# A change to a kernel

A Trainium2 kernel in raw Bass. Each change is traced through the code before it is run; then its result is given, and at the end why.

## The inputs

The reference program's inputs, by name, type and shape:

~~~text
x: float32 [6250, 96]
src: int32 [200000]
dst: int32 [200000]
edge_attr_96: float32 [200000, 96]
L0_gnn_W: float32 [96, 96]
L0_gnn_att_src: float32 [96]
L0_gnn_att_dst: float32 [96]
L0_gnn_bias: float32 [96]
L1_gnn_W_pre: float32 [96, 96]
L1_gnn_b_pre: float32 [96]
L1_gnn_W1: float32 [96, 96]
L1_gnn_b1: float32 [96]
L1_gnn_W2: float32 [96, 96]
L1_gnn_b2: float32 [96]
~~~

## The kernel

This version passes the check below. Parts that the changes do not touch are left out, as marked.

~~~python
from contextlib import ExitStack
import concourse.bass as bass
from concourse import mybir
FP32 = mybir.dt.float32
INT32 = mybir.dt.int32
ALU = mybir.AluOpType
ACT = mybir.ActivationFunctionType
AX = mybir.AxisListType
P = 128
TILES = 8
SLOTS = 5
RING = 3
WIN = 72
FAR = 2.0 ** 50
NEG = -1e30
SLOPE = 0.2
EPS = 1e-5
CB = 4
def gnn(nc, x, src, dst, edge_attr, w0, att_src, att_dst, bias0, w_pre, b_pre, w1, b1, w2, b2, out):
    N, D = x.shape
    E = src.shape[0]
    GE = P * TILES
    GROUPS = -(-E // GE)
    ROUNDS = (GROUPS - 1) // SLOTS
    LAST = GROUPS - 1
    LAST_E = E - LAST * GE
    LAST_T = next(t for t in range(1, TILES + 1) if LAST_E % t == 0 and LAST_E // t <= P)
    assert LAST == ROUNDS * SLOTS
    D1 = D + 1
    D2 = D + 2
    CN = CB * P
    CHUNKS = -(-N // CN)
    LAST_N = N - (CHUNKS - 1) * CN
    assert LAST_N <= P and CHUNKS % RING == 1
    FULL = N // P
    NP = CHUNKS * CN
    assert NP >= N + WIN
    TG = GROUPS // 2
    assert GROUPS == 2 * TG and TG <= P
    MB = 3
    MN = MB * P
    MCHUNKS = -(-(FULL + 1 - CB) // MB)
    REST_B = FULL + 1 - MCHUNKS * MB
    assert 1 <= REST_B <= CB
    STORED = 16 * (MCHUNKS + 2 + (REST_B > 1))
    DUE = 16
    assert MCHUNKS < DUE
    MAXW = -(-(N - 1) // WIN)
    BITS = N.bit_length()
    ctx = ExitStack()
    with ctx:
        def sb(name, shape, dt=FP32):
            return ctx.enter_context(nc.sbuf_tensor(name, shape, dt))
        def sem(name):
            return ctx.enter_context(nc.semaphore(name))
        def sems(name, n):
            return [sem(f"{name}{i}") for i in range(n)]
        table0 = nc.dram_tensor("table0", (N, D2), FP32, kind="Internal").ap()
        table1 = nc.dram_tensor("table1", (N, D), FP32, kind="Internal").ap()
        iota = sb("iota", [P, NP], mybir.dt.int16)
        adst = sb("adst", [P, NP])
        peak = sb("peak", [P, NP])
# ... lines 63 to 66 left out
        rows = sb("rows", [P, SLOTS, TILES * D2])
        attr = sb("attr", [P, SLOTS, TILES * D])
        onehot = sb("onehot", [P, SLOTS, TILES * WIN])
        other = sb("other", [P, TILES * WIN])
        score = sb("score", [P, TILES * WIN])
        top = sb("top", [P, WIN])
        top_col = sb("top_col", [WIN, 1])
        top_diag = sb("top_diag", [WIN, WIN])
        cand = sb("cand", [P, WIN])
        newp = sb("newp", [P, WIN])
        drop = sb("drop", [D1, WIN])
# ... lines 78 to 114 left out
        high = sb("high", [TG, 2])
        steps_i = sb("steps_i", [TG, MAXW], INT32)
        more = sb("more", [TG, 2, MAXW])
        extra = sb("extra", [TG, 2])
        line = sb("line", [1, 2, GROUPS])
        upto = sb("upto", [1, GROUPS])
        run = sb("run", [1, GROUPS])
        win_tab = sb("win_tab", [1, 3, GROUPS + 1], INT32)
        group_no = sb("group_no", [TG, 2], INT32)
        chunk_end = sb("chunk_end", [TG, MCHUNKS], INT32)
        begun = sb("begun", [TG, MCHUNKS, 2])
        begun_col = sb("begun_col", [2 * MCHUNKS, 1])
        since = sb("since", [1, MCHUNKS])
        ready = onehot[0:1, :, :].rearrange("p s n -> p (s n)")[:, 0:ROUNDS * MCHUNKS]\
            .rearrange("p (r c) -> p r c", c=MCHUNKS)
        ready_n = sb("ready_n", [1, ROUNDS + 2])
        due_tab = sb("due_tab", [1, ROUNDS + 1], INT32)
        bank = [ctx.enter_context(nc.psum_tensor(f"bank{i}", [P, 512], FP32)) for i in range(8)]
        parts = [(0, 2), (2, 4), (4, 8), (8, CHUNKS - 1)]
        s_x = sems("s_x", len(parts) + 1)
        s_w0 = sem("s_w0")
        s_w = sem("s_w")
        s_dsts = sem("s_dsts")
        s_const = sem("s_const")
        s_fill = sem("s_fill")
        s_prep = sem("s_prep")
        s_prepc = sem("s_prepc")
        s_line = sem("s_line")
        s_begun = sem("s_begun")
        s_since = sem("s_since")
        s_tab0 = sem("s_tab0")
        s_tab = sem("s_tab")
        s_mark = sem("s_mark")
# ... lines 148 to 184 left out
        class Edge:
            def __init__(self, n):
                self.src = sems(f"e{n}_src", SLOTS)
                self.dst = sems(f"e{n}_dst", SLOTS)
                self.attr = sems(f"e{n}_attr", SLOTS)
                self.rows = sems(f"e{n}_rows", SLOTS)
                self.go = sem(f"e{n}_go")
                self.free = sem(f"e{n}_free")
                self.pad = sem(f"e{n}_pad")
                self.acc = sem(f"e{n}_acc")
                self.v = sem(f"e{n}_v")
        class Top:
            def __init__(self, n):
                self.top = sem(f"{n}_top")
                self.topt = sem(f"{n}_topt")
                self.away = sem(f"{n}_away")
                self.diag = sem(f"{n}_diag")
                self.topb = sem(f"{n}_topb")
                self.score = sem(f"{n}_score")
                self.w = sem(f"{n}_w")
        e0, e1 = Edge(0), Edge(1)
        t0, tx = Top("t0"), Top("tx")
        x0_acc, x1_acc = sem("x0_acc"), sem("x1_acc")
        x0_v, x1_v = sem("x0_v"), sem("x1_v")
        e0_far = sem("e0_far")
        e1_hot, e1_msg, x1_hot = sem("e1_hot"), sem("e1_msg"), sem("x1_hot")
        p_top, px_top = bank[0][0:WIN, 0:P], bank[3][0:WIN, 0:P]
        p_topb, px_topb = bank[1][:, 0:WIN], bank[4][:, 0:WIN]
        p_acc0, px_acc0 = bank[2][0:D1, 0:WIN], bank[5][0:D1, 0:WIN]
        p_node, p_node2 = bank[6], bank[7]
        p_line = bank[7][0:1, 0:2 * GROUPS]
        p_begun = bank[7][0:2 * MCHUNKS, 2 * GROUPS:2 * GROUPS + TG]
        p_since = bank[7][0:1, 0:2 * MCHUNKS]
        p_acc1, px_acc1 = [bank[i][0:D, 0:WIN] for i in range(SLOTS)], bank[5][0:D, 0:WIN]
        assert SLOTS <= 5
        def by_tile(t):
            return t.rearrange("p (j n) -> p j n", j=TILES)
        def rows0(u):
            return rows[:, u, :].rearrange("p (j d) -> p j d", j=TILES)
        def rows1(u):
            return rows[:, u, 0:TILES * D].rearrange("p (j d) -> p j d", j=TILES)
        def over_tiles(t):
            return t[:, None, :].broadcast_to([P, TILES, WIN])
        def over_window(t):
            return t[:, :, None].broadcast_to([P, TILES, WIN])
        def by_block(t, w=D):
            return t[:, 0:CB * w].rearrange("p (b d) -> p b d", d=w)
        def columns(c):
            return bass.ds(c * CN, CN)
        def groups(eng, body, after_round=None):
            with eng.Fori(0, ROUNDS) as it:
                for u in range(SLOTS):
                    body(it * SLOTS + u, it, u)
                if after_round:
                    after_round(it)
            return body(LAST, ROUNDS, 0)
        due_regs = {}
        def due(eng, k, body):
            packed = eng.value_load(due_tab[0:1, bass.ds(k, 1)], min_val=0, max_val=(MCHUNKS + 1) * DUE)
            with eng.If((packed & (DUE - 1)) > 0):
                if eng not in due_regs:
                    due_regs[eng] = eng.alloc_register("due"), eng.alloc_register("chunk")
                n_reg, chunk_reg = due_regs[eng]
                eng.reg_alu(n_reg, packed, DUE - 1, ALU.bitwise_and)
                eng.reg_alu(chunk_reg, packed, DUE.bit_length() - 1, ALU.logical_shift_right)
                with eng.Fori(0, eng.snap(n_reg, min_val=0, max_val=MCHUNKS)):
                    body(eng.snap(chunk_reg, min_val=0, max_val=MCHUNKS - 1))
                    eng.reg_add(chunk_reg, chunk_reg, 1)
        def rest(eng, body):
            due(eng, ROUNDS, body)
            body(MCHUNKS, REST_B)
        def nodes(c, blocks):
            return bass.ds(c * MN, blocks * P)
        def chunks(eng, *stages, enter=None):
            most = max(lead for lead, _ in stages)
            rounds = (CHUNKS - most) // RING
            def peeled(t):
                for lead, body in stages:
                    c = t + lead
                    if 0 <= c < CHUNKS:
                        body(c, c % RING, c // RING)
# ... lines 266 to 273 left out
            for t in range(rounds * RING, CHUNKS):
                peeled(t)
        def gathered(g, it):
            return 16 * (TILES * it + (LAST_T if g is LAST else TILES))
        class Steps:
            def __init__(self, eng, s, base, most):
                self.eng, self.s, self.base, self.n, self.most = eng, s, base, 0, most
            def step(self, ins):
                self.n += 1
                assert self.n <= self.most
                ins.then_inc(self.s, 1)
            def wait(self, n=None):
                self.eng.wait_ge(self.s, self.base + (n or self.n))
            def link(self, ins):
                self.step(ins)
                self.wait()
            def done(self):
                assert self.n == self.most
        block = ctx.enter_context(nc.Block())
        @block.sync
        def _(sp):
# ... lines 295 to 307 left out
            def store_table():
                with sp.Fori(0, CHUNKS - 1) as c:
                    sp.wait_ge(a_row, c + 1)
                    sp.dma_start(table0[bass.ds(c * CN, CN), :].rearrange("(b p) d -> p b d", p=P),
                                 x1[:, bass.ds(c * CB, CB), :]).then_inc(a_st, 16)
                sp.wait_ge(a_row, CHUNKS)
                sp.dma_start(table0[(CHUNKS - 1) * CN:N, :], x1[0:LAST_N, (CHUNKS - 1) * CB, :]).then_inc(a_st, 16)
# ... lines 315 to 332 left out
            groups(sp, load_edges(e0, False))
            sp.wait_ge(e0.free, GROUPS + SLOTS)
            groups(sp, load_edges(e1, True))
        @block.gpsimd
        def _(pool):
# ... lines 338 to 342 left out
            pool.iota(chunk_end[:, :], pattern=[[MN, MCHUNKS]], base=MN, channel_multiplier=0)
            pool.iota(steps_i[:, :], pattern=[[WIN, MAXW]], base=WIN, channel_multiplier=0).then_inc(s_const, 1)
            pool.iota(iota[:, :], pattern=[[1, NP]], base=0, channel_multiplier=0).then_inc(s_const, 1)
            pool.wait_ge(s_const, 4)
            pool.memset(acc[D:D1, :], 1.0).then_inc(s_const, 1)
            def gather(e, table, width):
                def body(g, it, u):
                    pool.wait_ge(e.src[u], 16 * (it + 1))
                    pool.sem_inc(e.go, 1)
                    for j in range(LAST_T if g is LAST else TILES):
                        pool.indirect_dma_start(rows[:, u, j * width:(j + 1) * width], None, table,
                                                bass.IndirectOffsetOnAxis(ap=src_i[:, u, j:j + 1], axis=0))\
                            .then_inc(e.rows[u], 16)
                return body
            pool.wait_ge(a_st, 16 * CHUNKS)
# ... lines 358 to 361 left out
        def _(act):
# ... lines 363 to 373 left out
            act.dma_start(w_prex[0:D, :], w_pre).then_inc(s_w, 16)
            act.dma_start(w_prex[D:D1, :], b_pre.rearrange("(a d) -> a d", a=1)).then_inc(s_w, 16)
            act.dma_start(w1s[:, :], w1).then_inc(s_w, 16)
            act.dma_start(w2s[:, :], w2).then_inc(s_w, 16)
            act.dma_start(b1s[:, :], b1.rearrange("(d a) -> d a", a=1)).then_inc(s_w, 16)
            act.dma_start(b2s[:, :], b2.rearrange("(d a) -> d a", a=1)).then_inc(s_w, 16)
            act.dma_start(w0x[D:D1, 0:D], bias0.rearrange("(a d) -> a d", a=1)).then_inc(s_w, 16)
            def turned(c, u, r):
                act.wait_ge(a_t, c + 1)
                act.activation(acc[0:D, columns(c)], bank[6][0:D, :], ACT.Copy).then_inc(a_tc, 1)
            def columns0(c, u, r):
                act.wait_ge(a_col, c + 1)
                act.activation(adst[:, columns(c)], bank[u][:, :], ACT.Copy)
                act.activation(zcol[:, u, :], bank[3 + u][:, :], ACT.Copy, scale=SLOPE).then_inc(a_colc, 1)
            act.sem_inc(a_tc, 1)
            chunks(act, (1, turned), (0, columns0))
            def away(g, it, u):
                first = act.value_load(win_tab[0:1, 0, bass.ds(g, 1)], min_val=0, max_val=(MAXW + 1) << BITS)
                act.reg_alu(act_lo, first, (1 << BITS) - 1, ALU.bitwise_and)
                lo = act.snap(act_lo, min_val=0, max_val=N - 1)
                act.wait_ge(e0.dst[u], 16 * (it + 1))
                act.activation(far_dst[:, u, :], dst_i[:, u, :], ACT.Copy, scale=-FAR).then_inc(e0_far, 1)
                act.wait_ge(e0_far, g + 1)
                for j in range(TILES):
                    last = act.activation(by_tile(onehot[:, u, :])[:, j, :], iota[:, bass.ds(lo, WIN)], ACT.Square,
                                          scale=FAR, bias=far_dst[:, u, j:j + 1])
                last.then_inc(t0.away, 1)
            act_lo = act.alloc_register("window")
            def weights(g, it, u):
                if g is not LAST and u > 0:
                    away(g + 1, it + (u + 1) // SLOTS, (u + 1) % SLOTS)
                act.wait_ge(t0.score, g + 1)
                act.activation(fade[:, u, :], drop[:, :], ACT.Exp)
                act.activation(onehot[:, u, :], score[:, :], ACT.Exp).then_inc(t0.w, 1)
                further = act.value_load(win_tab[0:1, 1, bass.ds(g, 1)], min_val=0, max_val=MAXW)
                with act.If(further > 0):
                    before = act.value_load(win_tab[0:1, 2, bass.ds(g, 1)], min_val=0, max_val=GROUPS * MAXW)
                    with act.Fori(0, further) as k:
                        act.wait_ge(tx.score, before + k + 1)
                        act.activation(fade_x[:, :], drop[:, :], ACT.Exp)
                        act.activation(onehot_x[:, :], score[:, :], ACT.Exp).then_inc(tx.w, 1)
                if g is not LAST and u == SLOTS - 1:
                    with act.If(it < ROUNDS - 1):
                        away(g + 2, it + 1, 1)
            act.wait_ge(s_tab, 2)
            def middle(c, blocks=MB):
                act.wait_ge(m_rden, c + 1)
                for b in range(blocks):
                    last = act.activation(rowu[:, 0, b * D:(b + 1) * D], p_node[:, b * D1:b * D1 + D], ACT.Tanh,
                                          scale=rden[:, 0, b:b + 1])
                last.then_inc(m_th, 1)
                act.wait_ge(m_var, c + 1)
                act.activation(var[:, 1, 0:blocks], var[:, 0, 0:blocks], ACT.Sqrt).then_inc(m_dev, 1)
                act.wait_ge(m_x1t, c + 1)
                act.activation(colw[0:D, 0, 0:blocks * P], p_node2[0:D, 0:blocks * P], ACT.Copy)
                act.activation(acc[0:D, nodes(c, blocks)], p_node2[0:D, 0:blocks * P], ACT.Copy).then_inc(m_colw, 1)
                act.wait_ge(m_h, c + 1)
                act.wait_ge(m_st, 16 * (c + 1))
                act.activation(rowt[:, 0, 0:blocks * D], p_node2[:, 0:blocks * D], ACT.Gelu).then_inc(m_g, 1)
                act.wait_ge(m_g, c + 1)
                store(table1, c, blocks, m_st)
                act.activation(x1[:, bass.ds(c * MB, blocks), 0:D], by_block(xs[:, 0, :])[:, 0:blocks, :], ACT.Copy)\
                    .then_inc(m_kept, 1)
            def store(dram, c, blocks, stored):
                if c is not MCHUNKS:
                    act.dma_start(dram[bass.ds(c * MN, MN), :].rearrange("(b p) d -> p b d", p=P),
                                  by_block(rowt[:, 0, :])[:, 0:MB, :]).then_inc(stored, 16)
                    return
                full = blocks - 1
                if full:
                    act.dma_start(dram[c * MN:FULL * P, :].rearrange("(b p) d -> p b d", p=P),
                                  by_block(rowt[:, 0, :])[:, 0:full, :]).then_inc(stored, 16)
                act.dma_start(dram[FULL * P:N, :], by_block(rowt[:, 0, :])[0:N - FULL * P, full, :]).then_inc(stored, 16)
            act.sem_inc(t0.w, 1)
            act.sem_inc(m_st, 16)
            act.sem_inc(f_st, 16)
            away(0, 0, 0)
            away(1, 0, 1)
            groups(act, weights, lambda it: due(act, it, middle))
            rest(act, middle)
            def final(c, blocks=MB):
                act.wait_ge(f_y1, c + 1)
                act.activation(colw[0:D, 0, 0:blocks * P], p_node[0:D, 0:blocks * P], ACT.Gelu, bias=b1s[:, 0:1])\
                    .then_inc(f_g1, 1)
                act.wait_ge(f_y2, c + 1)
                act.activation(colv[0:D, 0, 0:blocks * P], p_node2[0:D, 0:blocks * P], ACT.Gelu, bias=b2s[:, 0:1])\
                    .then_inc(f_g2, 1)
                act.wait_ge(f_st, 16 * (c + 1))
                act.wait_ge(f_var, c + 1)
                act.activation(var[:, 1, 0:blocks], var[:, 0, 0:blocks], ACT.Sqrt).then_inc(f_dev, 1)
                act.wait_ge(f_o, c + 1)
                store(out, c, blocks, f_st)
# ... lines 466 to 470 left out
        def _(pe):
            pe.wait_ge(s_w0, 16 * 3)
            pe.wait_ge(s_const, 2)
            pe.wait_ge(s_fill, 2)
            pe.transpose(bank[7][0:D, 0:D], w0x[0:D, 0:D], ident[0:D, 0:D]).then_inc(s_prep, 1)
            pe.wait_ge(s_prepc, 1)
            pe.matmul(bank[7][0:D, 128:130], w0t[:, :], att[:, :], start=True, stop=True).then_inc(s_prep, 1)
            pe.wait_ge(s_prepc, 2)
            pe.matmul(bank[7][:, 256:256 + D], att_wide[:, :], w0t[:, :], start=True, stop=True).then_inc(s_prep, 1)
            pe.wait_ge(s_prepc, 3)
            def turn(c, u, r):
                pe.wait_ge(a_x, c + 1)
                pe.wait_ge(a_tc, c + 1)
                for b in range(CB):
                    last = pe.transpose(bank[6][0:D, b * P:(b + 1) * P], xs[:, u, b * D:(b + 1) * D], ident[:, :])
                last.then_inc(a_t, 1)
            def by_column(c, u, r):
                xt = acc[0:D, columns(c)]
                pe.wait_ge(a_tc, c + 2)
                pe.wait_ge(a_peak, c + 1)
                pe.matmul(bank[u][:, :], w0dst[:, :], xt, start=True, stop=True)
                pe.matmul(bank[3 + u][:, :], w0both[:, :], xt, start=True, stop=True).then_inc(a_col, 1)
            chunks(pe, (1, turn), (0, by_column))
            pe.wait_ge(s_tab0, 1)
# ... lines 495 to 503 left out
            pe.wait_ge(a_peak, CHUNKS + RING)
            pe.matmul(p_acc0, zeros[:, 0:D1], zeros[:, 0:WIN], start=True, stop=True).then_inc(e0.acc, 1)
            pe.wait_ge(s_tab, 2)
            def spread_top(t, top_t, topb, n):
                pe.wait_ge(t.top, n)
                pe.transpose(top_t, top[:, :], ident[:, :]).then_inc(t.topt, 1)
                pe.wait_ge(t.diag, n)
                pe.matmul(topb, ones[0:WIN, :], top_diag[:, :], start=True, stop=True).then_inc(t.topb, 1)
            def window_sum(total, weights, u, tiles):
                for j in tiles:
                    last = pe.matmul(total, rows0(u)[:, j, 0:D1], by_tile(weights)[:, j, :],
                                     start=j == 0, stop=j == TILES - 1)
                return last
            def attend(g, it, u):
                further = pe.value_load(win_tab[0:1, 1, bass.ds(g, 1)], min_val=0, max_val=MAXW)
                with pe.If(further > 0):
                    before = pe.value_load(win_tab[0:1, 2, bass.ds(g, 1)], min_val=0, max_val=GROUPS * MAXW)
                    with pe.Fori(0, further) as k:
                        spread_top(tx, px_top, px_topb, before + k + 1)
                        pe.wait_ge(tx.w, before + k + 1)
                        window_sum(px_acc0, onehot_x[:, :], u, range(TILES)).then_inc(x0_acc, 1)
                pe.wait_ge(t0.w, g + 2)
                pe.wait_ge(e0.free, g + SLOTS)
                window_sum(p_acc0, onehot[:, u, :], u, range(TILES // 2))
                if g is not LAST and u == SLOTS - 1:
                    due(pe, it, middle)
                if g is not LAST:
                    spread_top(t0, p_top, p_topb, g + 2)
                window_sum(p_acc0, onehot[:, u, :], u, range(TILES // 2, TILES)).then_inc(e0.acc, 1)
            def middle(c, blocks=MB):
                pe.wait_ge(m_col, c + 1)
                for b in range(blocks):
                    last = pe.matmul(p_node[:, b * D1:(b + 1) * D1], colv[:, 0, b * P:(b + 1) * P], w0x[:, :],
                                     start=True, stop=True)
                last.then_inc(m_t, 1)
                pe.wait_ge(m_x1, c + 1)
                for b in range(blocks):
# ... lines 541 to 552 left out
            def window1(total, hot, u, counted):
                for j in range(TILES):
                    last = pe.matmul(total, rows1(u)[:, j, :], by_tile(hot)[:, j, :],
                                     start=j == 0, stop=j == TILES - 1)
                last.then_inc(counted, 1)
            def gather_sum(g, it, u):
                pe.wait_ge(e1_hot, g + 1)
                pe.wait_ge(e1_msg, g + 1)
                window1(p_acc1[u], onehot[:, u, :], u, e1.acc)
                further = pe.value_load(win_tab[0:1, 1, bass.ds(g, 1)], min_val=0, max_val=MAXW)
                with pe.If(further > 0):
                    before = pe.value_load(win_tab[0:1, 2, bass.ds(g, 1)], min_val=0, max_val=GROUPS * MAXW)
                    with pe.Fori(0, further) as k:
                        pe.wait_ge(x1_hot, before + k + 1)
                        window1(px_acc1, onehot_x[:, :], u, x1_acc)
            def final(c, blocks=MB):
                pe.wait_ge(f_go, c + 1)
                pe.matmul(p_node[0:D, 0:blocks * P], w1s[:, :], acc[0:D, nodes(c, blocks)], start=True, stop=True)\
                    .then_inc(f_y1, 1)
                pe.wait_ge(f_g1, c + 1)
                pe.matmul(p_node2[0:D, 0:blocks * P], w2s[:, :], colw[0:D, 0, 0:blocks * P], start=True, stop=True)\
                    .then_inc(f_y2, 1)
                pe.wait_ge(f_s, c + 1)
                for b in range(blocks):
                    last = pe.transpose(p_node[:, b * D:(b + 1) * D], colv[0:D, 0, b * P:(b + 1) * P],
                                        ident[0:D, 0:D])
                last.then_inc(f_t, 1)
# ... lines 580 to 582 left out
        def _(v):
# ... lines 584 to 594 left out
            v.memset(w0x[D:D1, D:D1], 1.0)
            v.memset(w0x[0:D, D:D1], 0.0).then_inc(s_fill, 1)
            v.wait_ge(s_fill, 2)
            v.wait_ge(s_w0, 16 * 3)
            v.tensor_scalar(att_wide[:, :], ones[0:D, :], att[:, 0:1], None, ALU.mult)
            v.wait_ge(s_prep, 1)
            v.tensor_copy(w0t[:, :], bank[7][0:D, 0:D]).then_inc(s_prepc, 1)
            v.wait_ge(s_prep, 2)
            v.tensor_copy(w0att[:, :], bank[7][0:D, 128:130]).then_inc(s_prepc, 1)
            v.wait_ge(s_prepc, 2)
            v.tensor_scalar(w0dst[:, :], ones[0:D, :], w0att[:, 1:2], None, ALU.mult)
            v.tensor_scalar(w0both[:, :], ones[0:D, :], w0att[:, 0:1], w0att[:, 1:2], ALU.mult, ALU.add)
            v.wait_ge(s_prep, 3)
            v.tensor_copy(w0src[:, :], bank[7][:, 256:256 + D]).then_inc(s_prepc, 1)
            v.wait_ge(s_prepc, 3)
            def rows_made(c, u, r):
                v.wait_ge(a_in, c + 1)
                chunk = x1[:, bass.ds(c * CB, CB), :]
                v.tensor_tensor(by_block(rowu[:, u, :]), chunk[:, :, 0:D],
                                w0src[:, None, :].broadcast_to([P, CB, D]), ALU.mult).then_inc(a_v, 1)
                v.wait_ge(a_v, c + 1)
                v.tensor_reduce(chunk[:, :, D1], by_block(rowu[:, u, :]), AX.X, ALU.add).then_inc(a_row, 1)
            def spans():
                v.wait_ge(s_dsts, 64)
                v.wait_ge(s_const, 3)
                v.tensor_reduce(low[:, :], dsts[:, :, :], AX.X, ALU.min)
                v.tensor_reduce(high[:, :], dsts[:, :, :], AX.X, ALU.max).then_inc(s_v, 1)
                v.wait_ge(s_v, 1)
                v.tensor_tensor(high[:, :], high[:, :], low[:, :], ALU.subtract).then_inc(s_v, 1)
                v.wait_ge(s_v, 2)
                v.tensor_tensor(more[:, :, :], high[:, :, None].broadcast_to([TG, 2, MAXW]),
                                steps_i[:, None, :].broadcast_to([TG, 2, MAXW]), ALU.is_ge).then_inc(s_v, 1)
                v.tensor_tensor(begun[:, :, :], low[:, None, :].broadcast_to([TG, MCHUNKS, 2]),
                                chunk_end[:, :, None].broadcast_to([TG, MCHUNKS, 2]), ALU.is_lt).then_inc(s_v, 1)
                v.wait_ge(s_v, 4)
                v.tensor_tensor(begun[:, :, :], begun[:, :, :], group_no[:, None, :].broadcast_to([TG, MCHUNKS, 2]),
                                ALU.mult)
                v.tensor_reduce(extra[:, :], more[:, :, :], AX.X, ALU.add).then_inc(s_tab0, 1)
            def stage(c, u, r):
                v.tensor_copy(by_block(xs[:, u, :]), x1[:, bass.ds(c * CB, CB), 0:D]).then_inc(a_x, 1)
            def peaks(c, u, r):
                v.wait_ge(a_colc, c + 1)
                v.tensor_tensor(peak[:, columns(c)], bank[3 + u][:, :], zcol[:, u, :], ALU.max).then_inc(a_peak, 1)
            chunks(v, (8, rows_made), (2, stage), (0, peaks), enter=spans)
            v.wait_ge(s_line, 1)
# ... lines 640 to 643 left out
            v.scalar_tensor_tensor(win_tab[:, 0, 0:GROUPS], line[:, 1, :], float(1 << BITS), line[:, 0, :], ALU.mult, ALU.add)
            v.tensor_tensor_scan(upto[:, :], run[:, :], line[:, 1, :], 0.0, ALU.mult, ALU.add).then_inc(s_v, 1)
            v.wait_ge(s_v, 5)
            v.tensor_tensor(win_tab[:, 2, 0:GROUPS], upto[:, :], line[:, 1, :], ALU.subtract).then_inc(s_tab, 1)
            v.wait_ge(s_since, 1)
            v.wait_ge(s_const, 5)
            v.tensor_reduce(since[:, :], p_since.rearrange("p (c k) -> p c k", k=2), AX.X, ALU.max).then_inc(s_v, 1)
            v.wait_ge(s_v, 6)
            v.tensor_tensor(ready[:, :, :], since[:, None, :].broadcast_to([1, ROUNDS, MCHUNKS]),
# ... lines 653 to 656 left out
            v.wait_ge(s_v, 7)
            v.tensor_reduce(ready_n[:, 1:ROUNDS + 1], ready[:, :, :], AX.X, ALU.add).then_inc(s_v, 1)
            v.wait_ge(s_v, 8)
            v.scalar_tensor_tensor(due_tab[:, :], ready_n[:, 0:ROUNDS + 1], DUE - 1.0, ready_n[:, 1:ROUNDS + 2],
                                   ALU.mult, ALU.add).then_inc(s_tab, 1)
            v.wait_ge(s_tab, 2)
            v.wait_ge(a_peak, CHUNKS + RING)
            prev_reg = v.alloc_register("prev_window")
            now_reg = v.alloc_register("window")
            at_reg = v.alloc_register("at_window")
            def load_window(g):
                return v.value_load(win_tab[0:1, 0, bass.ds(g, 1)], min_val=0, max_val=(MAXW + 1) << BITS)
            windows = {}
            def set_window(before, now, u):
                if u == 0:
                    v.reg_mov(prev_reg, before)
                    v.reg_mov(now_reg, now)
                else:
                    windows["before"], windows["now"] = before, now
            def window(u, name):
                if u == 0:
                    windows["before"] = v.snap(prev_reg, min_val=0, max_val=N - 1)
                    windows["now"] = v.snap(now_reg, min_val=0, max_val=(MAXW + 1) << BITS)
                now = windows["now"]
                lo_reg, further_reg = v.alloc_register(f"lo_{name}"), v.alloc_register(f"further_{name}")
                v.reg_alu(lo_reg, now, (1 << BITS) - 1, ALU.bitwise_and)
                v.reg_alu(further_reg, now, BITS, ALU.logical_shift_right)
                lo = v.snap(lo_reg, True, min_val=0, max_val=N - 1)
                further = v.snap(further_reg, True, min_val=0, max_val=MAXW)
                return lo, further, windows["before"]
            def scores(st, lo, u):
                st.link(v.tensor_tensor(by_tile(other[:, :]), over_window(dst_i[:, u, :]),
                                        over_tiles(iota[:, bass.ds(lo, WIN)]), ALU.not_equal))
                st.link(v.scalar_tensor_tensor(by_tile(other[:, :]), by_tile(other[:, :]), NEG,
                                               over_window(rows0(u)[:, :, D1]), ALU.mult, ALU.add))
            def largest(t):
                v.tensor_reduce(top[:, :], other[:, :].rearrange("p (j n) -> p n j", j=TILES), AX.X, ALU.max)\
                    .then_inc(t.top, 1)
            def shift(st, lo):
                st.step(v.tensor_tensor(by_tile(score[:, :]), by_tile(other[:, :]),
                                        over_tiles(adst[:, bass.ds(lo, WIN)]), ALU.add))
            def new_peak(st, t, n, lo, p_top_, p_topb_, ahead=None):
                here = bass.ds(lo, WIN)
                v.wait_ge(t.topt, n)
                st.link(v.tensor_reduce(top_col[:, :], p_top_, AX.X, ALU.max))
                v.tensor_scalar(top_diag[:, :], ident[0:WIN, 0:WIN], top_col[:, 0:1], None, ALU.mult)\
                    .then_inc(t.diag, 1)
                v.scalar_tensor_tensor(score[:, :], score[:, :], SLOPE, score[:, :], ALU.mult, ALU.max)
                v.wait_ge(t.topb, n)
                st.link(v.tensor_tensor(cand[:, :], p_topb_, adst[:, here], ALU.add))
                st.link(v.scalar_tensor_tensor(cand[:, :], cand[:, :], SLOPE, cand[:, :], ALU.mult, ALU.max))
                st.link(v.tensor_tensor(newp[:, :], cand[:, :], peak[:, here], ALU.max))
                st.step(v.tensor_tensor(drop[:, :], peak[0:D1, here], newp[0:D1, :], ALU.subtract))
                v.tensor_tensor(by_tile(score[:, :]), by_tile(score[:, :]), over_tiles(newp[:, :]), ALU.subtract)\
                    .then_inc(t.score, 1)
                got = ahead() if ahead else None
                st.wait()
                st.step(v.tensor_tensor(peak[:, here], cand[:, :], peak[:, here], ALU.max))
                return got
            STEPS0 = 9
            STEPSX = 11
            def attend(g, it, u):
                lo, further, prev = window(u, f"0_{u}_{g is LAST}")
                st = Steps(v, e0.v, g * STEPS0, STEPS0)
                v.wait_ge(t0.away, g + 1)
                v.wait_ge(e0.rows[u], gathered(g, it))
                st.link(v.scalar_tensor_tensor(by_tile(other[:, :]), by_tile(onehot[:, u, :]), -1.0,
                                               over_window(rows0(u)[:, :, D1]), ALU.mult, ALU.add))
                largest(t0)
                v.wait_ge(t0.w, g + 1)
                shift(st, lo)
                after = new_peak(st, t0, g + 1, lo, p_top, p_topb, None if g is LAST else lambda: load_window(g + 1))
                before_here = bass.ds(prev, WIN)
                st.link(v.tensor_tensor(acc[:, before_here], acc[:, before_here], fade[:, (u - 1) % SLOTS, :], ALU.mult))
                v.wait_ge(e0.acc, g + 1)
                v.tensor_tensor(acc[:, before_here], acc[:, before_here], p_acc0, ALU.add).then_inc(e0.free, 1)
                st.done()
                with v.If(further > 0):
                    before = v.value_load(win_tab[0:1, 2, bass.ds(g, 1)], min_val=0, max_val=GROUPS * MAXW)
                    v.reg_mov(at_reg, lo)
                    with v.Fori(0, further) as k:
                        v.wait_ge(t0.w, g + 2)
                        v.reg_add(at_reg, at_reg, WIN)
                        at = v.snap(at_reg, min_val=0, max_val=N - 1)
                        n = v.snap(before + k, min_val=0, max_val=GROUPS * MAXW)
                        sx = Steps(v, x0_v, n * STEPSX, STEPSX)
                        scores(sx, at, u)
                        largest(tx)
                        shift(sx, at)
                        new_peak(sx, tx, n + 1, at, px_top, px_topb)
                        v.wait_ge(x0_acc, n + 1)
                        sx.link(v.tensor_tensor(acc[:, bass.ds(at, WIN)], acc[:, bass.ds(at, WIN)], fade_x[:, :], ALU.mult))
                        sx.link(v.tensor_tensor(acc[:, bass.ds(at, WIN)], acc[:, bass.ds(at, WIN)], px_acc0, ALU.add))
                        sx.done()
                if g is not LAST:
                    set_window(lo, after, (u + 1) % SLOTS)
                return lo
            def normed(st, y, blocks, made, rooted, n, to, given):
                for b in range(blocks):
                    last = v.bn_stats(bst[:, b, :], y[:, b, :])
                st.link(last)
                v.sem_inc(s_mark, 1)
                for b in range(blocks):
                    last = v.bn_aggr(mv[:, 0, 2 * b:2 * b + 2], bst[:, b, :])
                st.link(last)
                here = slice(0, blocks)
                v.tensor_scalar(var[:, 0, here], mv[:, 0, :].rearrange("p (b k) -> p b k", k=2)[:, here, 1], EPS, None,
                                ALU.add).then_inc(made, 1)
                v.wait_ge(rooted, n)
                st.link(v.reciprocal(rstd[:, 0, here], var[:, 1, here]))
# ... lines 767 to 771 left out
                for b in range(blocks):
                    last = v.tensor_scalar(to[:, b, :], y[:, b, :], mv[:, 0, 2 * b:2 * b + 1], rstd[:, 0, b:b + 1],
                                           ALU.subtract, ALU.mult)
                last.then_inc(given, 1)
            def middle(c, blocks=MB):
                st = Steps(v, m_v, c * 8, 8)
                v.tensor_copy(colv[:, 0, 0:blocks * P], acc[:, nodes(c, blocks)]).then_inc(m_col, 1)
                v.wait_ge(m_t, c + 1)
                st.link(v.tensor_scalar(den[:, 0, 0:blocks], by_block(p_node[:, :], D1)[:, 0:blocks, D], 1e-16, None,
                                        ALU.add))
                v.reciprocal(rden[:, 0, 0:blocks], den[:, 0, 0:blocks]).then_inc(m_rden, 1)
                v.wait_ge(m_th, c + 1)
                y = by_block(rowu[:, 0, :])[:, 0:blocks, :]
                st.link(v.tensor_tensor(y, y, x1[:, bass.ds(c * MB, blocks), 0:D], ALU.add))
                normed(st, y, blocks, m_var, m_dev, c + 1, by_block(xs[:, 0, :]), m_x1)
                st.done()
            def middle_due(it):
                v.wait_ge(e0.free, it * SLOTS + 2 * SLOTS - 1)
                due(v, it, middle)
            set_window(0, load_window(0), 0)
            prev = groups(v, attend, middle_due)
            v.wait_ge(e0.acc, GROUPS + 1)
            v.tensor_tensor(acc[:, bass.ds(prev, WIN)], acc[:, bass.ds(prev, WIN)], fade[:, 0, :], ALU.mult).then_inc(s_v, 1)
            v.wait_ge(s_v, 9)
            v.tensor_tensor(acc[:, bass.ds(prev, WIN)], acc[:, bass.ds(prev, WIN)], p_acc0, ALU.add).then_inc(e0.free, 1)
            v.wait_ge(e0.free, GROUPS + SLOTS)
            rest(v, middle)
            v.wait_ge(m_colw, MCHUNKS + 1)
            def message(g, it, u):
                lo, further, prev = window(u, f"1_{u}_{g is LAST}")
                v.wait_ge(e1.dst[u], 16 * (it + 1))
                v.tensor_tensor(by_tile(onehot[:, u, :]), over_window(dst_i[:, u, :]),
                                over_tiles(iota[:, bass.ds(lo, WIN)]), ALU.is_equal).then_inc(e1_hot, 1)
                v.wait_ge(e1.rows[u], gathered(g, it))
                v.wait_ge(e1.attr[u], 16 * (it + 1))
                v.tensor_tensor(rows[:, u, 0:TILES * D], rows[:, u, 0:TILES * D], attr[:, u, :], ALU.mult)\
# ... lines 808 to 810 left out
                here = bass.ds(prev, WIN)
                v.tensor_tensor(acc[0:D, here], acc[0:D, here], p_acc1[(u - 1) % SLOTS], ALU.add).then_inc(e1.free, 1)
                after = None if g is LAST else load_window(g + 1)
                with v.If(further > 0):
                    before = v.value_load(win_tab[0:1, 2, bass.ds(g, 1)], min_val=0, max_val=GROUPS * MAXW)
                    v.reg_mov(at_reg, lo)
                    with v.Fori(0, further) as k:
                        v.reg_add(at_reg, at_reg, WIN)
                        at = v.snap(at_reg, min_val=0, max_val=N - 1)
                        v.tensor_tensor(by_tile(onehot_x[:, :]), over_window(dst_i[:, u, :]),
                                        over_tiles(iota[:, bass.ds(at, WIN)]), ALU.is_equal).then_inc(x1_hot, 1)
                        v.wait_ge(x1_acc, before + k + 1)
                        v.wait_ge(e1.free, g + SLOTS)
                        v.tensor_tensor(acc[0:D, bass.ds(at, WIN)], acc[0:D, bass.ds(at, WIN)], px_acc1, ALU.add)\
                            .then_inc(x1_v, 1)
                        v.wait_ge(x1_v, before + k + 1)
                if g is not LAST:
                    set_window(lo, after, (u + 1) % SLOTS)
                return lo
            def final(c, blocks=MB):
# ... lines 831 to 833 left out
                v.tensor_tensor(colv[0:D, 0, 0:blocks * P], colv[0:D, 0, 0:blocks * P], acc[0:D, nodes(c, blocks)],
                                ALU.add).then_inc(f_s, 1)
                v.wait_ge(f_t, c + 1)
                y = by_block(rowu[:, 0, :])[:, 0:blocks, :]
# ... lines 838 to 842 left out
            def final_due(it):
                v.wait_ge(e1.free, it * SLOTS + 2 * SLOTS - 1)
                due(v, it, final)
# ... lines 846 to 853 left out
_INS = ['x', 'src', 'dst', 'edge_attr_96', 'L0_gnn_W', 'L0_gnn_att_src', 'L0_gnn_att_dst', 'L0_gnn_bias',
        'L1_gnn_W_pre', 'L1_gnn_b_pre', 'L1_gnn_W1', 'L1_gnn_b1', 'L1_gnn_W2', 'L1_gnn_b2']
def kernel(**inputs):
# ... lines 857 to 862 left out
    for name in _INS:
        a = _np.ascontiguousarray(inputs[name])
        arrays[f"in_{name}_dram"] = a
        args.append(nc.dram_tensor(f"in_{name}_dram", a.shape, _mybir.dt.from_np(a.dtype), kind="ExternalInput").ap())
    shape = inputs['x'].shape
    args.append(nc.dram_tensor("out_0_dram", shape, _mybir.dt.float32, kind="ExternalOutput").ap())
# ... lines 869 to 872 left out
~~~

## The check

Each version is built for the chip and then run in the instruction-level simulator with its race detector on. The run must end, and the outputs must be finite and agree with the reference within bounds. A version can fail by a data race, a semaphore race, a deadlock, NaN or inf, wrong values, a read of memory that it has not written, or a refusal by the build. The simulator fills memory that was never written with NaN and refuses most reads of bytes that still belong to an earlier tile.

## Change 1, to the kernel above

~~~diff
--- before.py
+++ after.py
@@ -129,7 +129,9 @@
             .rearrange("p (r c) -> p r c", c=MCHUNKS)
         ready_n = sb("ready_n", [1, ROUNDS + 2])
         due_tab = sb("due_tab", [1, ROUNDS + 1], INT32)
-        bank = [ctx.enter_context(nc.psum_tensor(f"bank{i}", [P, 512], FP32)) for i in range(8)]
+        pair = ctx.enter_context(nc.psum_tensor("pair", [P, 2, 512], FP32))
+        bank = [ctx.enter_context(nc.psum_tensor(f"bank{i}", [P, 512], FP32)) if i not in (3, 4) else pair[:, i - 3, :]
+                for i in range(8)]
         parts = [(0, 2), (2, 4), (4, 8), (8, CHUNKS - 1)]
         s_x = sems("s_x", len(parts) + 1)
         s_w0 = sem("s_w0")
@@ -201,6 +203,11 @@
                 self.diag = sem(f"{n}_diag")
                 self.topb = sem(f"{n}_topb")
                 self.score = sem(f"{n}_score")
+                self.slope = sem(f"{n}_slope")
+                self.given = sem(f"{n}_given")
+                self.shift = sem(f"{n}_shift")
+                self.newp = sem(f"{n}_newp")
+                self.newpb = sem(f"{n}_newpb")
                 self.w = sem(f"{n}_w")
         e0, e1 = Edge(0), Edge(1)
         t0, tx = Top("t0"), Top("tx")
@@ -208,9 +215,11 @@
         x0_v, x1_v = sem("x0_v"), sem("x1_v")
         e0_far = sem("e0_far")
         e1_hot, e1_msg, x1_hot = sem("e1_hot"), sem("e1_msg"), sem("x1_hot")
-        p_top, px_top = bank[0][0:WIN, 0:P], bank[3][0:WIN, 0:P]
-        p_topb, px_topb = bank[1][:, 0:WIN], bank[4][:, 0:WIN]
-        p_acc0, px_acc0 = bank[2][0:D1, 0:WIN], bank[5][0:D1, 0:WIN]
+        p_top, p_topb, p_newp = bank[0][0:WIN, 0:P], bank[1][:, 0:WIN], bank[1][:, P:P + WIN]
+        p_acc0, px_acc0 = bank[2][0:D1, 0:WIN], bank[2][0:D1, P:P + WIN]
+        HALF = TILES // 2 * WIN
+        p_slope = pair[:, :, 0:HALF].rearrange("p h (j n) -> p h j n", n=WIN)
+        p_src, p_dst = bank[5][:, 0:TILES], bank[5][:, P:P + WIN]
         p_node, p_node2 = bank[6], bank[7]
         p_line = bank[7][0:1, 0:2 * GROUPS]
         p_begun = bank[7][0:2 * MCHUNKS, 2 * GROUPS:2 * GROUPS + TG]
@@ -227,6 +236,8 @@
             return t[:, None, :].broadcast_to([P, TILES, WIN])
         def over_window(t):
             return t[:, :, None].broadcast_to([P, TILES, WIN])
+        def by_half(t):
+            return t.rearrange("p (h j n) -> p h j n", h=2, n=WIN)
         def by_block(t, w=D):
             return t[:, 0:CB * w].rearrange("p (b d) -> p b d", d=w)
         def columns(c):
@@ -399,9 +410,22 @@
                                           scale=FAR, bias=far_dst[:, u, j:j + 1])
                 last.then_inc(t0.away, 1)
             act_lo = act.alloc_register("window")
+            def given(g, it, u):
+                first = act.value_load(win_tab[0:1, 0, bass.ds(g, 1)], min_val=0, max_val=(MAXW + 1) << BITS)
+                act.reg_alu(act_lo, first, (1 << BITS) - 1, ALU.bitwise_and)
+                lo = act.snap(act_lo, min_val=0, max_val=N - 1)
+                act.wait_ge(t0.shift, g + 1)
+                act.activation(p_dst, adst[:, bass.ds(lo, WIN)], ACT.Copy)
+                act.wait_ge(e0.rows[u], gathered(g, it))
+                act.activation(p_src, rows0(u)[:, :, D1], ACT.Copy).then_inc(t0.given, 1)
             def weights(g, it, u):
+                given(g, it, u)
                 if g is not LAST and u > 0:
                     away(g + 1, it + (u + 1) // SLOTS, (u + 1) % SLOTS)
+                act.wait_ge(t0.shift, g + 2)
+                act.activation(p_slope, by_half(score[:, :]), ACT.Copy, scale=SLOPE).then_inc(t0.slope, 1)
+                act.wait_ge(t0.newp, g + 1)
+                act.activation(p_newp, newp[:, :], ACT.Copy).then_inc(t0.newpb, 1)
                 act.wait_ge(t0.score, g + 1)
                 act.activation(fade[:, u, :], drop[:, :], ACT.Exp)
                 act.activation(onehot[:, u, :], score[:, :], ACT.Exp).then_inc(t0.w, 1)
@@ -519,9 +543,10 @@
                 with pe.If(further > 0):
                     before = pe.value_load(win_tab[0:1, 2, bass.ds(g, 1)], min_val=0, max_val=GROUPS * MAXW)
                     with pe.Fori(0, further) as k:
-                        spread_top(tx, px_top, px_topb, before + k + 1)
+                        spread_top(tx, p_top, p_topb, before + k + 1)
                         pe.wait_ge(tx.w, before + k + 1)
                         window_sum(px_acc0, onehot_x[:, :], u, range(TILES)).then_inc(x0_acc, 1)
+                        pe.wait_ge(x0_v, (before + k + 1) * 11)
                 pe.wait_ge(t0.w, g + 2)
                 pe.wait_ge(e0.free, g + SLOTS)
                 window_sum(p_acc0, onehot[:, u, :], u, range(TILES // 2))
@@ -695,37 +720,41 @@
             def shift(st, lo):
                 st.step(v.tensor_tensor(by_tile(score[:, :]), by_tile(other[:, :]),
                                         over_tiles(adst[:, bass.ds(lo, WIN)]), ALU.add))
-            def new_peak(st, t, n, lo, p_top_, p_topb_, ahead=None):
-                here = bass.ds(lo, WIN)
+            def top_node(st, t, n):
                 v.wait_ge(t.topt, n)
-                st.link(v.tensor_reduce(top_col[:, :], p_top_, AX.X, ALU.max))
+                st.link(v.tensor_reduce(top_col[:, :], p_top, AX.X, ALU.max))
                 v.tensor_scalar(top_diag[:, :], ident[0:WIN, 0:WIN], top_col[:, 0:1], None, ALU.mult)\
                     .then_inc(t.diag, 1)
-                v.scalar_tensor_tensor(score[:, :], score[:, :], SLOPE, score[:, :], ALU.mult, ALU.max)
+            def candidate(st, t, n, here):
                 v.wait_ge(t.topb, n)
-                st.link(v.tensor_tensor(cand[:, :], p_topb_, adst[:, here], ALU.add))
+                st.link(v.tensor_tensor(cand[:, :], p_topb, adst[:, here], ALU.add))
                 st.link(v.scalar_tensor_tensor(cand[:, :], cand[:, :], SLOPE, cand[:, :], ALU.mult, ALU.max))
-                st.link(v.tensor_tensor(newp[:, :], cand[:, :], peak[:, here], ALU.max))
-                st.step(v.tensor_tensor(drop[:, :], peak[0:D1, here], newp[0:D1, :], ALU.subtract))
-                v.tensor_tensor(by_tile(score[:, :]), by_tile(score[:, :]), over_tiles(newp[:, :]), ALU.subtract)\
-                    .then_inc(t.score, 1)
-                got = ahead() if ahead else None
-                st.wait()
-                st.step(v.tensor_tensor(peak[:, here], cand[:, :], peak[:, here], ALU.max))
-                return got
-            STEPS0 = 9
+            STEPS0 = 8
             STEPSX = 11
             def attend(g, it, u):
                 lo, further, prev = window(u, f"0_{u}_{g is LAST}")
                 st = Steps(v, e0.v, g * STEPS0, STEPS0)
                 v.wait_ge(t0.away, g + 1)
-                v.wait_ge(e0.rows[u], gathered(g, it))
+                v.wait_ge(t0.given, g + 1)
+                here = bass.ds(lo, WIN)
                 st.link(v.scalar_tensor_tensor(by_tile(other[:, :]), by_tile(onehot[:, u, :]), -1.0,
-                                               over_window(rows0(u)[:, :, D1]), ALU.mult, ALU.add))
+                                               over_window(p_src), ALU.mult, ALU.add))
                 largest(t0)
                 v.wait_ge(t0.w, g + 1)
-                shift(st, lo)
-                after = new_peak(st, t0, g + 1, lo, p_top, p_topb, None if g is LAST else lambda: load_window(g + 1))
+                v.tensor_tensor(by_tile(score[:, :]), by_tile(other[:, :]), over_tiles(p_dst), ALU.add)                    .then_inc(t0.shift, 1)
+                top_node(st, t0, g + 1)
+                v.wait_ge(t0.slope, g + 1)
+                st.step(v.tensor_tensor(by_half(score[:, :]), by_half(score[:, :]), p_slope, ALU.max))
+                candidate(st, t0, g + 1, here)
+                v.tensor_tensor(newp[:, :], cand[:, :], peak[:, here], ALU.max).then_inc(t0.newp, 1)
+                v.wait_ge(t0.newp, g + 1)
+                st.step(v.tensor_tensor(drop[:, :], peak[0:D1, here], newp[0:D1, :], ALU.subtract))
+                after = None if g is LAST else load_window(g + 1)
+                v.wait_ge(t0.newpb, g + 1)
+                v.tensor_tensor(by_tile(score[:, :]), by_tile(score[:, :]), over_tiles(p_newp), ALU.subtract)\
+                    .then_inc(t0.score, 1)
+                st.wait()
+                st.step(v.tensor_tensor(peak[:, here], cand[:, :], peak[:, here], ALU.max))
                 before_here = bass.ds(prev, WIN)
                 st.link(v.tensor_tensor(acc[:, before_here], acc[:, before_here], fade[:, (u - 1) % SLOTS, :], ALU.mult))
                 v.wait_ge(e0.acc, g + 1)
@@ -739,11 +768,20 @@
                         v.reg_add(at_reg, at_reg, WIN)
                         at = v.snap(at_reg, min_val=0, max_val=N - 1)
                         n = v.snap(before + k, min_val=0, max_val=GROUPS * MAXW)
+                        there = bass.ds(at, WIN)
                         sx = Steps(v, x0_v, n * STEPSX, STEPSX)
                         scores(sx, at, u)
                         largest(tx)
                         shift(sx, at)
-                        new_peak(sx, tx, n + 1, at, px_top, px_topb)
+                        top_node(sx, tx, n + 1)
+                        v.scalar_tensor_tensor(score[:, :], score[:, :], SLOPE, score[:, :], ALU.mult, ALU.max)
+                        candidate(sx, tx, n + 1, there)
+                        sx.link(v.tensor_tensor(newp[:, :], cand[:, :], peak[:, there], ALU.max))
+                        sx.step(v.tensor_tensor(drop[:, :], peak[0:D1, there], newp[0:D1, :], ALU.subtract))
+                        v.tensor_tensor(by_tile(score[:, :]), by_tile(score[:, :]), over_tiles(newp[:, :]),
+                                        ALU.subtract).then_inc(tx.score, 1)
+                        sx.wait()
+                        sx.step(v.tensor_tensor(peak[:, there], cand[:, :], peak[:, there], ALU.max))
                         v.wait_ge(x0_acc, n + 1)
                         sx.link(v.tensor_tensor(acc[:, bass.ds(at, WIN)], acc[:, bass.ds(at, WIN)], fade_x[:, :], ALU.mult))
                         sx.link(v.tensor_tensor(acc[:, bass.ds(at, WIN)], acc[:, bass.ds(at, WIN)], px_acc0, ALU.add))
~~~

### Trace

Step 1. The hunks, in order.
- Hunk 1: `bank[3]` and `bank[4]` become views `pair[:, i - 3, :]` of one PSUM tensor `pair` of shape [P, 2, 512]. The other six banks stay separate tensors.
- Hunk 2: `Top` gains semaphores `slope`, `given`, `shift`, `newp`, `newpb`, for both `t0` and `tx`.
- Hunk 3: `px_top` and `px_topb` go. `p_newp` is bank 1 columns 128 to 199, `px_acc0` is bank 2 columns 128 to 199, `p_slope` lies in the pair, and `p_src` and `p_dst` lie in bank 5.
- Hunk 4: helper `by_half`.
- Hunk 5: ScalarE gains `given`, and in `weights` two further copies into PSUM (`p_slope`, `p_newp`) with waits on `t0.shift` and `t0.newp`.
- Hunk 6: TensorE's further windows use `p_top`, `p_topb`, and wait `x0_v` for 11 per window.
- Hunk 7: `new_peak` is split into `top_node` and `candidate`. VectorE's `attend` reads `p_src`, `p_dst`, `p_slope`, `p_newp`. `STEPS0` goes from 9 to 8.
- Hunk 8: the further-window body is written out inline with `tx`.

Step 2. PSUM space and shapes. `pair` takes 2 x 512 x 4 = 4096 bytes per partition, which is two 2 KiB banks. With six others the total is 8 banks, 16 KiB, the whole of PSUM and no more. `HALF` is 4 x 72 = 288 columns, so `p_slope` is [P, 2, 4, 72] with halves 512 columns apart. `by_half(score)` splits 576 columns into the same [P, 2, 4, 72]. The shapes agree. Each matmul on `bank[3 + u]` still targets 512 columns of one bank, the limit in the Trainium skill's PSUM page.

Step 3. Operand legality. ScalarE writes fp32 into PSUM in `act.activation(p_dst, ...)`, `p_src`, `p_slope`, `p_newp`; the skill's PSUM page allows that. VectorE reads one PSUM tensor per instruction: `over_window(p_src)` beside `onehot`, `over_tiles(p_dst)` beside `other`, `p_slope` beside `score`, `over_tiles(p_newp)` beside `score`. No instruction takes two PSUM inputs. GpSimd touches none of these.

Step 4. Do the step counts agree with `STEPS0 = 8`? In `attend`: `other` link 1, `top_col` link 2 (in `top_node`), the `p_slope` max 3, `cand` twice 4 and 5, `drop` 6, `peak` 7, the `fade` multiply 8. `st.done()` holds. For the extra window: `scores` 2, `shift` 3, `top_col` 4, `cand` 6, `newp` 7, `drop` 8, `peak` 9, the two `acc` links 11. That equals `STEPSX` and the literal 11 in `pe.wait_ge(x0_v, (before + k + 1) * 11)`.

Step 5. Who increments `t0.shift`, and how often? The name is new with hunk 2, so any increment of it has to stand on an added line. The added lines hold exactly one: `v.tensor_tensor(by_tile(score[:, :]), by_tile(other[:, :]), over_tiles(p_dst), ALU.add)` with `.then_inc(t0.shift, 1)`, once per group in VectorE's `attend`. The function `shift(st, lo)` steps `st` only, and does not touch the semaphore. The lines that start ScalarE's groups are `act.sem_inc(t0.w, 1)`, `act.sem_inc(m_st, 16)`, `act.sem_inc(f_st, 16)`; none is for `shift`. On VectorE, the lines before `prev = groups(v, attend, middle_due)` are `set_window(0, load_window(0), 0)` and definitions. So after VectorE's shift of group g the count is g + 1, and before group 0's shift it is 0.

Step 6. Who waits for it? In `given`: `act.wait_ge(t0.shift, g + 1)`, then the copies to `p_dst` and `p_src`, the second with `.then_inc(t0.given, 1)`. In `weights`: `act.wait_ge(t0.shift, g + 2)` ahead of the `p_slope` copy. The second threshold fits a semaphore that begins at 1: the first wait would mean that the previous group's shift has read `p_dst`, and the second that this group's shift has written `score`. Question: does it begin at 1? Step 5 shows it begins at 0.

Step 7. First trip, g = 0, u = 0. ScalarE runs `away(0, 0, 0)` and `away(1, 0, 1)`, so `t0.away` can reach 2. These need only `win_tab`, `e0.dst` and the `onehot` writes, none of which depends on `t0.shift`. Then `weights(0, ...)` starts with `given(0, ...)`, which stops at `act.wait_ge(t0.shift, 1)` with the count at 0.

VectorE in `attend(0, ...)`: `v.wait_ge(t0.away, 1)` passes. The next line is `v.wait_ge(t0.given, 1)`. The only increment of `t0.given` is on the `p_src` copy behind ScalarE's wait. VectorE's increment of `t0.shift` comes later in its own program, behind this wait. Each engine's next step sits behind the other's, on each engine's single instruction stream. The Trainium skill's architecture page states that engines meet only through semaphores, so nothing else frees either.

Step 8. Could another engine break the circle? TensorE's `attend` increments `e0.acc`, `t0.topt`, `t0.topb`, `tx.topt`, `tx.topb`, `x0_acc` and, in `middle`, `m_t`, `m_x1t` and `m_h`; it also waits `pe.wait_ge(t0.w, g + 2)`, that is 2, and the count is 1 from ScalarE's start. SP and GpSimd increment edge and row semaphores only. None touches `t0.shift` or `t0.given`. So the circle is closed on every schedule, before the first result of group 0.

Step 9. The later trips, as a check of the reading. In a middle group g = 7, after 7 completed groups the count would be 7, and `given(7)` would want 8: the same stop. At LAST, `weights` would want `t0.shift` at GROUPS + 1, while only GROUPS increments exist in total. So even without the first wait the last one could not be met.

Step 10. Remaining places, briefly. `p_src` shares bank 5 with `p_dst`; ScalarE writes `p_dst` after the previous shift, and `p_src` after the wait on `e0.rows`. VectorE reads `p_src` before that group's shift, so the ScalarE copies of the next group are meant to be held by `t0.shift`. `p_newp` shares bank 1 with `p_topb`: VectorE reads `p_topb` in `candidate` before `newp` is given, so TensorE's write is over by then. TensorE's next `t0.topb` write needs `t.diag` of the next group, which VectorE issues after its subtract; VectorE's `link` waits order it. `px_acc0` shares bank 2 with `p_acc0`; the added `x0_v` wait keeps TensorE from it until VectorE has added the extra sum. None of these is reached.

Step 11. Does anything fail sooner? Prologue work (`turned`, `columns0`, `by_column`, `peaks`) uses the banks with the same subscripts, now through views, and the same semaphores. The printed lines show no refusal by the build and no new access before group 0. The first failure is the circle of step 7: ScalarE at `t0.shift >= 1`, VectorE at `t0.given >= 1`. It is certain on every schedule, and no race found ranks above it. The forecast is that the run stops with all engines waiting.

Verdict before the run: it deadlocks (chance of passing: 2 in 100).

### Result

The version deadlocked.

~~~text
DeadlockException: Deadlock detected!
simulate(): machine quiescent with 12 timeline(s) still parked — deadlock:
  Core 0: DVE waits for ACT, ACT waits for DVE.
  The program has branches, so an instruction said to be still to come may never run.
  Core 0: DVE is stuck at I-2967 (TensorScalarPtr, kernel.py:740): t0_given (Sem212) is 0 and must be >= 1. ACT I-743 (Activation, kernel.py:420) would add 1, but comes 4 instructions after I-4945, where ACT is stuck; 5 more instructions would add to it.
  Core 0: ACT is stuck at I-4945 (FusedRegOps, just before kernel.py:418): t0_shift (Sem213) is 0 and must be >= 1. DVE I-2975 (TensorTensor, kernel.py:744) would add 1, but comes 3 instructions after I-2967, where DVE is stuck; 5 more instructions would add to it.
  Core 0: PE is stuck at I-1717 (Matmult, kernel.py:533): t0_top (Sem205) is 0 and must be >= 1. DVE I-2973 (TensorReduce, kernel.py:718) would add 1, but comes 2 instructions after I-2967, where DVE is stuck; 5 more instructions would add to it.
  Core 0: SP is stuck at I-4919 (FusedRegOps, just before kernel.py:331): e0_free (Sem176) is 4 and must be >= 5. DVE I-3030 (TensorTensor, kernel.py:761) would add 1, but comes 27 instructions after I-2967, where DVE is stuck; 6 more instructions would add to it.
  Core 0: PL is stuck at I-371 (EventSemaph
~~~

## Trying a fix

Steps 5 to 7 found it: DVE at line 740 waits for `t0_given` (Sem212), 0 of 1, while ACT before line 418 waits for `t0_shift` (Sem213), 0 of 1. A repair supplies the starting count that both thresholds assume. The printed message breaks off at PL.

~~~diff
--- before.py
+++ after.py
@@ -470,4 +470,5 @@
                 act.dma_start(dram[FULL * P:N, :], by_block(rowt[:, 0, :])[0:N - FULL * P, full, :]).then_inc(stored, 16)
             act.sem_inc(t0.w, 1)
+            act.sem_inc(t0.shift, 1)
             act.sem_inc(m_st, 16)
             act.sem_inc(f_st, 16)
~~~

With one count at the start, `given(0)` passes, VectorE's shift brings 2 for the `p_slope` copy, and LAST finds GROUPS + 1. Each later shift follows ScalarE's earlier wait through `t0.given`, so the extra count lets no write overtake a read. The risk is what the deadlock hid: the shared banks 1, 2 and 5, and the `x0_v` wait. Their printed orders hold, so a pass is likely. Chance of passing: 86 in 100.

The patched version passed the check.

The pass confirms that the one starting count breaks the circle and that the run ends with outputs within the check's bounds; the patched version was not run on a chip. The patch cures the fault. It adds no wait, so no overlap and no part of the change is given up. No run tested the `pair`, `p_newp` or `x0_v` hunks alone, so none is proven by itself. The printed lines show no other place to mend.

## Why change 1 failed

The deciding rule comes from the code and the message: a wait needs an increment that is not stuck behind that wait. The old kernel had no such circle: at that place VectorE waited for `t0.away` and `e0.rows[u]`, and there was no `t0.given` or `t0.shift`. The Trainium skill's page on debugging hangs lists an unsatisfiable set of semaphore waits as a usual cause, so a chip should hang too (not run).

The trace in hindsight. The forecast before the first run was right. Steps 5 to 7 decided it: one increment of `t0.shift`, no starting value, and two waits facing each other.

Step 7 is loose: `away` "need only `win_tab`, `e0.dst` and the `onehot` writes" omits `act.wait_ge(e0_far, g + 1)`, which ScalarE's own copy meets.

Step 8: "SP and GpSimd increment edge and row semaphores only" is false: SP also increments `a_st`, GpSimd `s_const`. Neither frees the circle.

Step 10: "VectorE's `link` waits order it" is loose for `p_newp`: the subtract increments `t0.score`, not `e0.v`, and it is the `link` on the later `fade` multiply that covers it. `t0.w`, which ScalarE raises after `t0.score`, and for which VectorE waits before the next `t.diag`, in a further window as well, orders it too.

The patched version's pass leaves no reported race in those accesses.

To carry over. When a change adds a handshake between two engines, trace the first group on both and find for each wait the increments that meet it, a starting count included. If each of two facing waits still lacks an increment that comes after the other wait in program order, neither is passed. Here the thresholds are g + 1 before the step and g + 2 after it, with one increment per group, so the semaphore needs a starting count of 1. In the patched version each engine's increment still follows its wait for the other; the starting count opens the circle.
